# A change to a kernel

A Trainium2 kernel in Tile for eight cores. Each change is traced through the code before it is run; then its result is given, and at the end why.

## The inputs

From the reference program:

~~~python
kernel_name = 'mk_sandwich_d1_jaxref_r4_36eee2'
~~~

The reference program's inputs, by name, type and shape, before any split over the cores:

~~~text
L0_attn_x: bfloat16 [4, 1024, 512]
L0_attn_w_qkv: bfloat16 [1536, 512]
L0_attn_b_qkv: bfloat16 [1536]
L0_attn_w_out: bfloat16 [512, 512]
L0_attn_b_out: bfloat16 [512]
L0_ffn_gate_w: bfloat16 [512, 1536]
L0_ffn_up_w: bfloat16 [512, 1536]
L0_ffn_down_w: bfloat16 [1536, 512]
L0_ffn_gate_scale: bfloat16 [1536]
L0_ffn_up_scale: bfloat16 [1536]
L0_ffn_down_scale: bfloat16 [512]
~~~

## The kernel

This version passes the check below.

~~~python
import math
from contextlib import ExitStack
import ml_dtypes
import numpy as np
import concourse.bass as bass
import concourse.tile as tile
from concourse import mybir
from concourse.libnrt import (
    PhysicalAddress,
    get_dma_mask_from_physical,
    logical_to_physical_core_id,
)
N_CORES = 8
FAST = 8
H = 16
CH = 128
D = 512
I = 1536
EPS = 1e-5
CORES = ("core_a", "core_b", "hbm")
BF = mybir.dt.bfloat16
F32 = mybir.dt.float32
ALU = mybir.AluOpType
ACT = mybir.ActivationFunctionType
E = mybir.EngineType
ENGINES = {E.PE, E.Activation, E.DVE, E.Pool, E.SP}
def input_shard_spec():
    return {
        "L0_attn_x": (("core_a", "core_b"), "hbm", None),
        "L0_ffn_gate_w": (CORES, None),
        "L0_ffn_up_w": (CORES, None),
        "L0_ffn_down_w": (CORES, None),
    }
def _tables():
    start = 2.0 ** (-(2.0 ** (-(math.log2(H) - 3))))
    slopes = np.array([start ** (i + 1) for i in range(H)], dtype=np.float32)
    lam = np.exp(-slopes).astype(np.float32)
    pos = np.arange(CH, dtype=np.float64)
    l64 = lam.astype(np.float64)
    diff = pos[None, :] - pos[:, None]
    dm = np.where(
        diff[None] >= 0, l64[:, None, None] ** np.maximum(diff, 0.0)[None], 0.0
    )
    dm = dm.reshape(4, 4, CH, CH).transpose(2, 1, 0, 3).reshape(CH, H * CH)
    head = np.arange(4)[None, :] * 4 + (np.arange(128) // 32)[:, None]
    decq = l64[head][:, :, None] ** (pos + 1.0)[None, None, :]
    deck = l64[None, :] ** (CH - 1.0 - pos)[:, None]
    lamc = l64[head] ** CH
    blk = (np.arange(128)[:, None] // 32 == np.arange(128)[None, :] // 32).astype(
        np.float64
    )
    powers = lamc[:, None, :] ** np.arange(4)[None, :, None]
    lamp = np.concatenate([powers, powers[:, ::-1]], axis=1).reshape(128, 32)
    later = deck[:, None, :] * l64[None, None, :] ** (CH * np.arange(3, 0, -1))[None, :, None]
    return dict(
        later=np.repeat(later, 32, axis=2).reshape(CH, 3 * D),
        ident=np.eye(128),
        dm=dm,
        decq=decq.reshape(128, 512),
        deck=np.repeat(deck, 32, axis=1),
        blk=blk,
        lamp=lamp,
    )
def kernel(tc, ins, outs):
    nc = tc.nc
    x_in = ins["L0_attn_x"]
    w_qkv, b_qkv = ins["L0_attn_w_qkv"], ins["L0_attn_b_qkv"]
    w_out, b_out = ins["L0_attn_w_out"], ins["L0_attn_b_out"]
    out = outs[0]
    T = _tables()
    bf = ml_dtypes.bfloat16
    tb = {
        k: nc.inline_tensor(T[k].astype(np.float32 if k == "lamp" else bf), name="tab_" + k)
        for k in T
    }
    groups = [list(range(N_CORES))]
    def target(arm, r):
        logical = arm.logical - arm.logical % 8 + r
        phys = logical_to_physical_core_id(logical, arm.node_id_4)
        pa = PhysicalAddress.from_phys(phys)
        return dict(
            pid=pa.pnc,
            routing_id=pa.rid,
            dma_engine_mask=get_dma_mask_from_physical(arm.pa.phys, phys),
        )
    with (
        tc.sbuf_pool(name="const", bufs=1) as cp,
        tc.sbuf_pool(name="act", bufs=1) as ap_,
        tc.sbuf_pool(name="work", bufs=3) as wp,
        tc.psum_pool(name="ps", bufs=8) as pp,
        tc.manual_schedule(engines=ENGINES),
        ExitStack() as stack,
    ):
        def w4k(name):
            return ap_.tile([128, 4, 512], BF, name=name, tag="w4k", bufs=9)
        x_sb = [cp.tile([128, 512], BF, name=f"x_sb{c}") for c in range(4)]
        ident = cp.tile([128, 128], BF, name="ident")
        dm = cp.tile([128, 4, 4, 128], BF, name="dm")
        decq = cp.tile([128, 4, 128], BF, name="decq")
        deck = cp.tile([128, 512], BF, name="deck")
        blk = cp.tile([128, 128], BF, name="blk")
        later = cp.tile([128, 3, 512], BF, name="later")
        lamp = cp.tile([128, 32], F32, name="lamp")
        woT = cp.tile([128, 4, 512], BF, name="woT")
        bv = cp.tile([128, 512], BF, name="bv")
        bo = cp.tile([128, 512], BF, name="bo")
        ones = cp.tile([128, 128], BF, name="ones")
        dsc = cp.tile([128, 768], BF, name="dsc")
        bqk = cp.tile([128, 8], BF, name="bqk")
        sraw = cp.tile([128, 1536], BF, name="sraw")
        mhalf = cp.tile([128, 2], F32, name="mhalf")
        heat = cp.tile([128, 512], BF, name="heat")
        zero = cp.tile([128, 128], BF, name="zero")
        warm = cp.tile([128, 1], F32, name="warm")
        sin = cp.tile([128, 128], BF, name="sin")
        sout = cp.tile([128, 128], BF, name="sout")
        wg = cp.tile([128, 4, 1536], BF, name="wg")
        wu = cp.tile([128, 4, 1536], BF, name="wu")
        wd = cp.tile([128, 8, 768], BF, name="wd")
        fraw = cp.tile([128, 1536], BF, name="fraw")
        draw = cp.tile([128, 768], BF, name="draw")
        fq = cp.tile([128, 12, 128], BF, name="fq")
        dq = cp.tile([128, 768], BF, name="dq")
        recv = cp.tile([128, 7, 4, 512], BF, name="recv")
        fin = [cp.tile([128, 512], BF, name=f"fin{c}") for c in range(4)]
        u_sb = [cp.tile([128, 512], BF, name=f"u_sb{c}") for c in range(4)]
        nm = [cp.tile([128, 1], F32, name=f"nm{c}") for c in range(4)]
        wraw = {i: w4k(f"wraw{i}") for i in (2, 1, 0, 3)}
        xv = x_in[0].rearrange("(c p) d -> p c d", p=128)
        nc.scalar.dma_start(out=ident[:], in_=tb["ident"][:])
        nc.gpsimd.memset(warm[:], 0.0)
        nc.gpsimd.memset(mhalf[:], -0.5)
        nc.scalar.activation(out=warm[:], in_=warm[:], func=ACT.Silu)
        for c in range(4):
            nc.sync.dma_start(out=x_sb[c][:], in_=xv[:, c, :])
        nc.vector.memset(heat[:], 0.0)
        hps = pp.tile([128, 512], F32, name="ps")
        for _ in range(10):
            nc.tensor.matmul(hps[:], lhsT=heat[:, 0:128], rhs=heat[:], start=True, stop=True)
        wqv = w_qkv.rearrange("(t p) d -> p t d", p=128)
        for i in (2, 1):
            nc.sync.dma_start(out=wraw[i][:], in_=wqv[:, 4 * i : 4 * i + 4, :])
        nc.scalar.dma_start(
            out=bqk[:], in_=b_qkv[0:1024].rearrange("(g p) -> p g", p=128)
        )
        nc.scalar.dma_start(out=bv[:], in_=b_qkv[1024:1536].partition_broadcast(128))
        nc.scalar.dma_start(out=deck[:], in_=tb["deck"][:])
        nc.sync.dma_start(out=fraw[0:64, :], in_=ins["L0_ffn_gate_w"][:, :])
        nc.sync.dma_start(out=fraw[64:128, :], in_=ins["L0_ffn_up_w"][:, :])
        nc.sync.dma_start(
            out=draw[:],
            in_=ins["L0_ffn_down_w"][:, :].flatten().rearrange("(q c) -> q c", c=768),
        )
        nc.sync.dma_start(
            out=sraw[0:64, :], in_=ins["L0_ffn_gate_scale"][:].partition_broadcast(64)
        )
        nc.sync.dma_start(
            out=sraw[64:128, :], in_=ins["L0_ffn_up_scale"][:].partition_broadcast(64)
        )
        nc.sync.dma_start(out=wraw[0][:], in_=wqv[:, 0:4, :])
        nc.sync.dma_start(out=lamp[:], in_=tb["lamp"][:])
        nc.sync.dma_start(out=blk[:], in_=tb["blk"][:])
        nc.sync.dma_start(out=later[:].rearrange("p c d -> p (c d)"), in_=tb["later"][:])
        nc.sync.dma_start(out=decq[:].rearrange("p g c -> p (g c)"), in_=tb["decq"][:])
        nc.sync.dma_start(out=wraw[3][:], in_=w_out.rearrange("(t p) d -> p t d", p=128))
        nc.sync.dma_start(out=dm[:].rearrange("p j g c -> p (j g c)"), in_=tb["dm"][:])
        nc.gpsimd.memset(bo[:], 0.0)
        nc.gpsimd.memset(zero[:], 0.0)
        nc.gpsimd.memset(ones[:], 1.0)
        nc.sync.dma_start(out=bo[0:1, :], in_=b_out[:].rearrange("(o d) -> o d", o=1))
        ds = ins["L0_ffn_down_scale"]
        dsv = dsc[:].rearrange("(a two) c -> a two c", two=2)
        nc.sync.dma_start(out=dsv[:, 0, 0:512], in_=ds[:].partition_broadcast(64))
        nc.sync.dma_start(out=dsv[:, 0, 512:768], in_=ds[0:256].partition_broadcast(64))
        nc.sync.dma_start(out=dsv[:, 1, 0:256], in_=ds[256:512].partition_broadcast(64))
        nc.sync.dma_start(out=dsv[:, 1, 256:768], in_=ds[:].partition_broadcast(64))
        def small(name, n=1):
            return wp.tile([128, n], F32, name=name, bufs=8)
        def moments(*srcs):
            k = len(srcs)
            st, mv, ve, rs = small(f"st{k}", 6 * k), small("mv", 2), small("ve"), small("rs")
            for i, src in enumerate(srcs):
                nc.vector.bn_stats(out=st[:, 6 * i : 6 * i + 6], in_=src)
            nc.vector.bn_aggr(out=mv[:], in_=st[:])
            nc.vector.tensor_scalar(
                out=ve[:], in0=mv[:, 1:2], scalar1=EPS, scalar2=None, op0=ALU.add
            )
            nc.gpsimd.tensor_tensor(out=rs[:], in0=ve[:], in1=mhalf[:, 0:1], op=ALU.pow)
            return mv[:, 0:1], rs[:, 0:1], mv[:, 1:2]
        def neg_shift(dst, mean, rs):
            nc.gpsimd.tensor_scalar(
                out=dst, in0=mean, scalar1=rs, scalar2=-1.0, op0=ALU.mult, op1=ALU.mult
            )
        def bank(dt=F32, shape=None):
            return pp.tile(shape or [128, 512], dt, name="ps")
        tk = [slice(c * 128, c * 128 + 128) for c in range(4)]
        def w_block(i, k2, copy=nc.scalar.copy):
            ps = bank(BF, [128, 2, 512])
            for kk in range(2):
                kt = 2 * k2 + kk
                for t in range(4):
                    nc.tensor.transpose(
                        ps[:, kk, tk[t]], wraw[i][:, t, tk[kt]], ident[:],
                    )
            dst = woT if i == 3 else wT[i]
            copy(out=dst[:, 2 * k2 : 2 * k2 + 2, :], in_=ps[:])
        xT = w4k("xT")
        def x_norm(c, m):
            xn = wp.tile([128, 512], BF, name="xn", bufs=4)
            nc.vector.tensor_scalar(
                out=xn[:], in0=x_sb[c][:], scalar1=m[0], scalar2=m[1],
                op0=ALU.subtract, op1=ALU.mult,
            )
            return xn
        def x_block(c, xn):
            ps = bank(BF, [128, 4, 128])
            for kt in range(4):
                nc.tensor.transpose(ps[:, kt, :], xn[:, tk[kt]], ident[:])
            nc.scalar.copy(out=xT[:, :, tk[c]], in_=ps[:])
        wT = {i: w4k(f"wT{i}") for i in (1, 2, 0)}
        def stats_pair(cs):
            mv = cp.tile([128, 4], F32, name=f"mvx{cs[0]}")
            sts = []
            for c in cs:
                sts.append(small("st", 6))
                nc.vector.bn_stats(out=sts[-1][:], in_=x_sb[c][:])
            return mv, sts
        vx = []
        def rstd_pair(mv, sts):
            ve, rs = cp.tile([128, 2], F32, name=f"vx{len(vx)}"), small("rs2", 2)
            vx.extend((mv[:, 2 * i : 2 * i + 1], ve[:, i : i + 1]) for i in range(2))
            for i in range(2):
                nc.vector.bn_aggr(out=mv[:, 2 * i : 2 * i + 2], in_=sts[i][:])
            nc.vector.tensor_scalar(
                out=ve[:], in0=mv[:].rearrange("p (i k) -> p i k", k=2)[:, :, 1],
                scalar1=EPS, scalar2=None, op0=ALU.add,
            )
            nc.gpsimd.tensor_tensor(out=rs[:], in0=ve[:], in1=mhalf[:], op=ALU.pow)
            return [(mv[:, 2 * i : 2 * i + 1], rs[:, i : i + 1]) for i in range(2)]
        xn = {}
        pa = rstd_pair(*stats_pair((0, 1)))
        pb = rstd_pair(*stats_pair((2, 3)))
        for c in range(4):
            xn[c] = x_norm(c, (pa + pb)[c])
        w_block(2, 0)
        x_block(0, xn[0])
        x_block(1, xn[1])
        w_block(2, 1, nc.vector.tensor_copy)
        x_block(2, xn[2])
        x_block(3, xn[3])
        cc = stack.enter_context(
            tc.collective(
                replica_groups=groups,
                shared_outs=[wg[:], wu[:], wd[:], sin[:], recv[:]],
                sems=11,
            )
        )
        U16 = mybir.dt.uint16
        class Quant:
            def __init__(self, raw, n):
                self.raw, self.n = raw, n
                self.m = wp.tile([128, n], BF, name="qm", bufs=3)
                self.b = wp.tile([128, n], BF, name="qb", bufs=1)
                self.t = wp.tile([128, n], F32, name="qt", bufs=2)
            def a(self):
                nc.vector.tensor_scalar(
                    out=self.m[:].bitcast(U16), in0=self.raw.bitcast(U16), scalar1=0x7FFF,
                    scalar2=None, op0=ALU.bitwise_and,
                )
                nc.vector.tensor_scalar(
                    out=self.b[:], in0=self.m[:], scalar1=464.0, scalar2=3.402e38,
                    op0=ALU.is_gt, op1=ALU.mult,
                )
                nc.vector.tensor_tensor(
                    out=self.m[:], in0=self.m[:], in1=self.b[:], op=ALU.max
                )
                nc.vector.tensor_scalar(
                    out=self.m[:], in0=self.m[:], scalar1=1.5 * 2.0**-6, scalar2=2.0**20,
                    op0=ALU.max, op1=ALU.mult,
                )
            def t_(self, eng):
                eng.tensor_tensor(
                    out=self.t[:], in0=self.m[:], in1=self.raw, op=ALU.add
                )
            def r(self, dst, f, eng):
                eng.tensor_tensor(
                    out=dst, in0=f(self.t[:]), in1=f(self.m[:]), op=ALU.subtract
                )
        def fview(a):
            return a.rearrange("q (p t) -> q t p", t=12)
        def f_scale(h):
            p = slice(64 * h, 64 * h + 64)
            nc.gpsimd.tensor_tensor(
                out=fq[:, :, p], in0=fq[:, :, p],
                in1=sraw[:, 768 * h : 768 * h + 768].rearrange("q (p t) -> q t p", t=12),
                op=ALU.mult,
            )
        def gather(k, dst, src, kk):
            inc = cc.remote_dma_broadcast_einops(
                dst, src, remote_sem=cc.sems[k],
                repeat="R (p k) c -> S (R p) k c", sizes=dict(p=16, k=kk),
            )
            cc.wait_inc(cc.sems[k], inc, acquire=[dst])
        def gather_gate_up():
            for h in range(2):
                for w, dst in enumerate((wg, wu)):
                    gather(
                        (w, 9 + w)[h], dst[:, :, 768 * h : 768 * h + 768],
                        fq[64 * w : 64 * w + 64, 6 * h : 6 * h + 6, :].rearrange(
                            "q t p -> q (t p)"
                        ), 4,
                    )
        dqs = cp.tile([128, 768], BF, name="dqs")
        v_sb = w4k("v_sb")
        vd = w4k("vd")
        def v_block(c):
            ps = bank()
            for kt in range(4):
                nc.tensor.matmul(
                    ps[:], lhsT=xT[:, kt, tk[c]], rhs=wT[2][:, kt, :],
                    start=kt == 0, stop=kt == 3,
                )
            return ps
        def v_evict(c, ps):
            nc.vector.tensor_tensor(out=v_sb[:, c, :], in0=ps[:], in1=bv[:], op=ALU.add)
        def v_decay(c):
            nc.vector.tensor_tensor(out=vd[:, c, :], in0=v_sb[:, c, :], in1=deck[:], op=ALU.mult)
        def proj_T(dst, wt, bias, g, lo, hi):
            ps = bank()
            for kt in range(4):
                nc.tensor.matmul(
                    ps[:, 0 : hi - lo], lhsT=wt[:, kt, tk[g]], rhs=xT[:, kt, lo:hi],
                    start=kt == 0, stop=kt == 3,
                )
            nc.scalar.activation(
                out=dst[:, g, lo:hi], in_=ps[:, 0 : hi - lo], func=ACT.Identity,
                bias=bias[:, g : g + 1],
            )
        kd = w4k("kd")
        kdp = {}
        def kd_block(c):
            kdp[c] = bank(BF, [128, 4, 128])
            for g in range(4):
                nc.tensor.transpose(kdp[c][:, g, :], kT[:, g, tk[c]], ident[:])
        def kd_evict(c, copy):
            copy(out=kd[:, c, :], in_=kdp[c][:].rearrange("p g d -> p (g d)"))
        def kv_block(c, ps):
            for g in range(4):
                for j in range(4):
                    h = slice(g * 128 + 32 * j, g * 128 + 32 * j + 32)
                    nc.tensor.matmul(
                        ps[32 * j : 32 * j + 32, c % 3 * 128 + 32 * g : c % 3 * 128 + 32 * g + 32],
                        lhsT=kd[:, c, h], rhs=vd[:, c, h], start=True, stop=True,
                        skip_group_check=True, tile_position=(0, 32 * j),
                    )
        def lam_view(c0, c1):
            n = c1 - c0
            return lamp[:, 4 * c0 : 4 * c1].unsqueeze(2).to_broadcast([128, 4 * n, 32])
        def by32(a):
            return a.rearrange("p (n d) -> p n d", d=32)
        kvs = cp.tile([128, 384], F32, name="kvs")
        L = [None, kvs[:, 0:128]] + [cp.tile([128, 128], F32, name=f"L{c}")[:] for c in (2, 3)]
        vl = [wp.tile([128, 512], BF, name="xn", bufs=4) for c in range(3)]
        def v_later(c):
            nc.vector.tensor_tensor(
                out=vl[c][:], in0=v_sb[:, c, :], in1=later[:, c, :], op=ALU.mult
            )
        def carry_block(ps):
            for c in range(4):
                for g in range(4):
                    for j in range(4):
                        h = slice(g * 128 + 32 * j, g * 128 + 32 * j + 32)
                        nc.tensor.matmul(
                            ps[32 * j : 32 * j + 32, 32 * g : 32 * g + 32],
                            lhsT=kd[:, c, h], rhs=vd[:, 3, h] if c == 3 else vl[c][:, h],
                            start=c == 0 and g == 0, stop=c == 3,
                            skip_group_check=True, tile_position=(0, 32 * j),
                        )
        def local_states():
            for c in (2, 3):
                nc.gpsimd.tensor_tensor(
                    out=by32(L[c]), in0=by32(L[c - 1]), in1=lam_view(1, 2), op=ALU.mult
                )
                nc.gpsimd.tensor_tensor(
                    out=L[c], in0=L[c], in1=kvs[:, 128 * c - 128 : 128 * c], op=ALU.add
                )
        tS = [sin[:]] + [cp.tile([128, 128], BF, name=f"tS{c}")[:] for c in (1, 2, 3)]
        def mix_state(c):
            nc.gpsimd.tensor_tensor(
                out=by32(tS[c]), in0=by32(sin[:]), in1=lam_view(c, c + 1), op=ALU.mult
            )
            nc.gpsimd.tensor_tensor(out=tS[c], in0=tS[c], in1=L[c], op=ALU.add)
        kT = w4k("kT")
        q0 = Quant(fraw[:, 0:768], 768)
        q1 = Quant(fraw[:, 768:1536], 768)
        qT = w4k("qT")
        qd = w4k("qd")
        qD = Quant(draw[:], 768)
        def q_half(h, g0=0, g1=4):
            for g in range(g0, g1):
                proj_T(qT, wT[0], bqk[:, 0:4], g, 256 * h, 256 * h + 256)
        def k_proj(g):
            proj_T(kT, wT[1], bqk[:, 4:8], g, 0, 512)
        def q_decay(h):
            nc.vector.tensor_tensor(
                out=qd[:, :, 256 * h : 256 * h + 256].rearrange("p g (c t) -> p g c t", t=128),
                in0=qT[:, :, 256 * h : 256 * h + 256].rearrange("p g (c t) -> p g c t", t=128),
                in1=decq[:].unsqueeze(2).to_broadcast([128, 4, 2, 128]),
                op=ALU.mult,
            )
        S = w4k("S")
        sc, sm, aT = {}, {}, {}
        def flat(a):
            return a.rearrange("p g c -> p (g c)")
        def state(c):
            nc.vector.tensor_tensor(
                out=S[:, c, :].rearrange("p (g j d) -> p g j d", g=4, d=32),
                in0=by32(tS[c]).unsqueeze(2).to_broadcast([128, 4, 4, 32]),
                in1=by32(blk[:]).unsqueeze(1).to_broadcast([128, 4, 4, 32]),
                op=ALU.mult,
            )
        def scores(c):
            sc[c] = [bank() for _ in range(4)]
            for g in range(4):
                for j in range(4):
                    pr = slice(32 * j, 32 * j + 32)
                    nc.tensor.matmul(
                        sc[c][j][:, tk[g]], lhsT=kT[pr, g, tk[c]], rhs=qT[pr, g, tk[c]],
                        start=True, stop=True,
                    )
        def pre_mask(c, pool_js=(3,), act_js=(2,)):
            sm[c] = [wp.tile([128, 4, 128], BF, name="sm", bufs=8) for j in range(4)]
            for j in act_js + pool_js:
                nc.scalar.copy(out=flat(sm[c][j][:]), in_=sc[c][j][:])
        def mask_pool(c, js=(3,)):
            for j in js:
                nc.gpsimd.tensor_tensor(
                    out=sm[c][j][:], in0=sm[c][j][:], in1=dm[:, j], op=ALU.mult
                )
        def mask(c, js, direct=True):
            for j in js:
                s = sm[c][j][:]
                nc.vector.tensor_tensor(
                    out=s, in1=dm[:, j], op=ALU.mult,
                    in0=sc[c][j][:].rearrange("p (g t) -> p g t", t=128) if direct else s,
                )
        aps = {}
        def av_intra(c):
            ps = aps[c] = bank()
            for g in range(4):
                for j in range(4):
                    pr = slice(32 * j, 32 * j + 32)
                    nc.tensor.matmul(
                        ps[pr, tk[g]],
                        lhsT=v_sb[:, c, g * 128 + 32 * j : g * 128 + 32 * j + 32],
                        rhs=sm[c][j][:, g, :], start=g == 0, stop=False,
                        skip_group_check=True, tile_position=(0, 32 * j),
                    )
        def av_inter(c):
            ps = aps[c]
            for g in range(4):
                nc.tensor.matmul(
                    ps[:, tk[g]], lhsT=S[:, c, tk[g]], rhs=qd[:, g, tk[c]], start=False,
                    stop=True, skip_group_check=True,
                )
            aT[c] = wp.tile([128, 4, 128], BF, name="aT")
            nc.scalar.copy(out=aT[c][:].rearrange("p g t -> p (g t)"), in_=ps[:])
        def av(c):
            av_intra(c)
            av_inter(c)
        yps = {}
        def out_proj(c):
            yps[c] = bank()
            nc.tensor.matmul(yps[c][:], lhsT=ones[:], rhs=bo[:], start=True, stop=False)
            for g in range(4):
                nc.tensor.matmul(
                    yps[c][:], lhsT=aT[c][:, g, :], rhs=woT[:, g, :], start=False, stop=g == 3,
                )
        m1, m2, x2 = {}, {}, {}
        cov, mu, vy = {}, {}, {}
        def res_a(c):
            m1[c] = moments(yps[c][:])
            junk = wp.tile([128, 512], BF, name="junk", bufs=1)
            cov[c] = small("cov")
            nc.vector.scalar_tensor_tensor(
                out=junk[:], in0=yps[c][:], scalar=m1[c][0], in1=x_sb[c][:],
                op0=ALU.subtract, op1=ALU.mult, accum_out=cov[c][:],
            )
        def res_b(c):
            my, rs, vary = m1[c]
            t, ve, mu[c], rs2 = small("t"), small("ve"), small("mu"), small("rs")
            nc.vector.tensor_scalar(
                out=cov[c][:], in0=cov[c][:], scalar1=2.0 / D, scalar2=None, op0=ALU.mult
            )
            nc.vector.tensor_scalar(
                out=t[:], in0=vary, scalar1=rs, scalar2=cov[c][:, 0:1],
                op0=ALU.mult, op1=ALU.add,
            )
            nc.vector.tensor_scalar(
                out=mu[c][:], in0=my, scalar1=rs, scalar2=vx[c][0], op0=ALU.mult, op1=ALU.add
            )
            nc.vector.tensor_scalar(
                out=ve[:], in0=t[:], scalar1=rs, scalar2=vx[c][1], op0=ALU.mult, op1=ALU.add
            )
            nc.gpsimd.tensor_tensor(out=rs2[:], in0=ve[:], in1=mhalf[:, 0:1], op=ALU.pow)
            nc.vector.scalar_tensor_tensor(
                out=u_sb[c][:], in0=yps[c][:], scalar=rs, in1=x_sb[c][:],
                op0=ALU.mult, op1=ALU.add,
            )
            neg_shift(nm[c][:], my, rs)
            m2[c] = (mu[c][:, 0:1], rs2[:, 0:1])
        def res_c(c):
            x2[c] = wp.tile([128, 512], BF, name="x2")
            nc.vector.tensor_scalar(
                out=x2[c][:], in0=u_sb[c][:], scalar1=m2[c][0], scalar2=m2[c][1],
                op0=ALU.subtract, op1=ALU.mult,
            )
        SEGS = [slice(c * 128, c * 128 + 128) for c in range(4)]
        seg_of = [0, 1, 2, 3]
        x2T = [
            cp.tile([128, 4, s.stop - s.start], BF, name=f"x2T{i}") for i, s in enumerate(SEGS)
        ]
        def x2_block(c):
            s = seg_of[c]
            ps = bank(BF, [128, 4, 128])
            for kt in range(4):
                nc.tensor.transpose(
                    ps[:, kt, :], x2[c][:].rearrange("q (p k) -> q k p", k=4)[:, kt, :], ident[:]
                )
            o = c * 128 - SEGS[s].start
            nc.scalar.copy(out=x2T[s][:, :, o : o + 128], in_=ps[:])
        fT = [
            cp.tile([128, 12, s.stop - s.start], BF, name=f"fT{i}") for i, s in enumerate(SEGS)
        ]
        pending = []
        def gate_up(s, t2):
            flush()
            n = SEGS[s].stop - SEGS[s].start
            pg, pu = bank(), bank()
            for ps, w in ((pg, wg), (pu, wu)):
                for i in range(2):
                    t = 2 * t2 + i
                    for kt in range(4):
                        nc.tensor.matmul(
                            ps[:, i * n : i * n + n], lhsT=w[:, kt, t * 128 : t * 128 + 128],
                            rhs=x2T[s][:, kt, :], start=kt == 0, stop=kt == 3,
                        )
            gsl = wp.tile([128, 512], BF, name="gsl")
            nc.scalar.activation(out=gsl[:, 0 : 2 * n], in_=pg[:, 0 : 2 * n], func=ACT.Silu)
            pending.append((s, t2, n, pu, gsl))
        def flush():
            while pending:
                s, t2, n, pu, gsl = pending.pop()
                nc.vector.tensor_tensor(
                    out=fT[s][:, 2 * t2 : 2 * t2 + 2, :].rearrange("p i n -> p (i n)"),
                    in0=pu[:, 0 : 2 * n], in1=gsl[:, 0 : 2 * n], op=ALU.mult,
                )
        wdv = wd[:].rearrange("p k c -> p (k c)").rearrange("p (t d) -> p t d", d=512)
        ov = out.rearrange("b (h c p) d -> (b h) c p d", h=2, p=128)
        def down(c, cols=((0, 512),)):
            o = c * 128 - SEGS[seg_of[c]].start
            parts = []
            for lo, hi in cols:
                ps = bank()
                for t in range(12):
                    nc.tensor.matmul(
                        ps[:, 0 : hi - lo], lhsT=fT[seg_of[c]][:, t, o : o + 128],
                        rhs=wdv[:, t, lo:hi], start=t == 0, stop=t == 11,
                    )
                parts.append((lo, hi, ps))
            return parts
        def final(c, parts):
            n = len(parts)
            mean, rs, _ = moments(*[ps[:, 0 : hi - lo] for lo, hi, ps in parts])
            sh = small("sh")
            nc.gpsimd.tensor_scalar(
                out=sh[:], in0=mean, scalar1=rs, scalar2=nm[c][:, 0:1],
                op0=ALU.mult, op1=ALU.subtract,
            )
            f = wp.tile([128, 512], F32, name="f", bufs=2)
            for lo, hi, ps in parts:
                nc.vector.scalar_tensor_tensor(
                    out=f[:, lo:hi], in0=ps[:, 0 : hi - lo], scalar=rs, in1=u_sb[c][:, lo:hi],
                    op0=ALU.mult, op1=ALU.add,
                )
            nc.vector.tensor_scalar(
                out=fin[c][:], in0=f[:], scalar1=sh[:, 0:1], scalar2=None, op0=ALU.subtract
            )
        def send(c):
            last = c == 3
            for arm in tc.SwitchCoreId([E.Pool, E.SP], n=128):
                r = arm.logical % 8
                if r:
                    to = target(arm, 0)
                    wide = bin(to["dma_engine_mask"]).count("1") == 16
                    cc.remote_dma(
                        recv[:, r - 1, c, :], fin[c][:],
                        remote_sem=cc.sems[FAST if last and wide else 4 + c], **to,
                    )
                else:
                    nc.sync.dma_start(out=ov[0, c], in_=fin[c][:])
                    size = [bin(target(arm, s)["dma_engine_mask"]).count("1") for s in range(1, 8)]
                    sets = [(4 + c, list(range(1, 8)))]
                    if last:
                        near = [s for s in range(1, 8) if size[s - 1] == 16]
                        far = [s for s in range(1, 8) if size[s - 1] != 16]
                        sets = [(FAST, near), (4 + c, far)]
                    for sem, ranks in sets:
                        runs = []
                        for s in ranks:
                            if runs and runs[-1][1] == s:
                                runs[-1][1] = s + 1
                            else:
                                runs.append([s, s + 1])
                        if not ranks:
                            continue
                        cc.wait_inc(
                            cc.sems[sem], sum(size[s - 1] for s in ranks),
                            acquire=[recv[:, lo - 1 : hi - 1, c, :] for lo, hi in runs],
                        )
                        for lo, hi in runs:
                            nc.sync.dma_start(
                                out=ov[lo:hi, c].rearrange("r p d -> p r d"),
                                in_=recv[:, lo - 1 : hi - 1, c, :],
                            )
        q0.a()
        v_evict(0, v_block(0))
        w_block(1, 0)
        w_block(1, 1)
        q0.t_(nc.gpsimd)
        q0.r(fq[:, :, 0:64], fview, nc.gpsimd)
        v_evict(1, v_block(1))
        v_decay(0)
        q1.a()
        q1.t_(nc.gpsimd)
        v_evict(2, v_block(2))
        v_decay(1)
        v_evict(3, v_block(3))
        v_decay(2)
        v_decay(3)
        f_scale(0)
        for c in range(3):
            v_later(c)
        qD.a()
        k_proj(0)
        w_block(0, 0)
        k_proj(1)
        w_block(0, 1)
        k_proj(2)
        k_proj(3)
        q1.r(fq[:, :, 64:128], fview, nc.vector)
        f_scale(1)
        q_half(0, 0, 2)
        for c in range(4):
            kd_block(c)
            kd_evict(c, nc.vector.tensor_copy)
        q_half(0, 2, 4)
        kva, kvb = bank(), bank()
        carry_block(kvb)
        for c in range(3):
            kv_block(c, kva)
        scores(0)
        nc.vector.tensor_copy(out=sout[:], in_=kvb[:, 0:128])
        pre_mask(0)
        w_block(3, 0)
        w_block(3, 1)
        for arm in tc.SwitchCoreId([E.Pool], n=128):
            r = arm.logical % 8
            cc.remote_dma(
                sin[:], (zero if r % 2 else sout)[:], remote_sem=cc.sems[3],
                **target(arm, r ^ 1),
            )
        cc.wait_inc(cc.sems[3], 16, acquire=[sin[:]])
        mask_pool(0)
        gather_gate_up()
        mask(0, (0, 1))
        scores(1)
        nc.scalar.copy(out=kvs[:], in_=kva[:, 0:384])
        pre_mask(1, (3,), ())
        mix_state(1)
        mask_pool(1)
        mask(0, (2,), False)
        q_decay(0)
        av_intra(0)
        state(0)
        av_inter(0)
        mask(1, (0, 1, 2))
        out_proj(0)
        state(1)
        local_states()
        av_intra(1)
        av_inter(1)
        res_a(0)
        out_proj(1)
        q_half(1)
        res_b(0)
        res_a(1)
        res_c(0)
        x2_block(0)
        scores(2)
        res_b(1)
        gate_up(0, 0)
        pre_mask(2, (2, 3), (0,))
        mix_state(2)
        mask_pool(2, (2, 3))
        mix_state(3)
        q_decay(1)
        res_c(1)
        state(2)
        gate_up(0, 1)
        x2_block(1)
        mask(2, (1,))
        mask(2, (0,), False)
        gate_up(0, 2)
        scores(3)
        pre_mask(3, (2, 3), (0,))
        state(3)
        av(2)
        mask_pool(3, (2, 3))
        gate_up(0, 3)
        mask(3, (1,))
        out_proj(2)
        mask(3, (0,), False)
        gate_up(0, 4)
        av(3)
        res_a(2)
        gate_up(0, 5)
        out_proj(3)
        res_b(2)
        gate_up(1, 0)
        res_a(3)
        gate_up(1, 1)
        res_c(2)
        res_b(3)
        gate_up(1, 2)
        x2_block(2)
        qD.t_(nc.vector)
        qD.r(dqs[:], lambda a: a, nc.gpsimd)
        gate_up(1, 3)
        res_c(3)
        gate_up(1, 4)
        nc.vector.tensor_tensor(out=dqs[:], in0=dqs[:], in1=dsc[:], op=ALU.mult)
        gather(2, wd[:], dqs[:], 8)
        gate_up(1, 5)
        x2_block(3)
        for t in range(6):
            gate_up(2, t)
        ps = down(0)
        flush()
        final(0, ps)
        send(0)
        ps = down(1)
        final(1, ps)
        send(1)
        ps = down(2)
        final(2, ps)
        for t in range(6):
            gate_up(3, t)
        send(2)
        flush()
        ps = down(3, ((0, 384), (384, 512)))
        final(3, ps)
        send(3)
~~~

## The check

Each version is built for the chip and then run in the instruction-level simulator with its race detector on. The run must end, and the outputs must be finite and agree with the reference within bounds. A version can fail by a data race, a semaphore race, a deadlock, NaN or inf, wrong values, a read of memory that it has not written, or a refusal by the build. The simulator fills memory that was never written with NaN and refuses most reads of bytes that still belong to an earlier tile. Tile gives a tile its slot at its first write; tiles of one tag take their slots in the order in which the code first writes them, while other ready work may be reordered; a deadlock over slots is found when the kernel is built.

## Change 1, to the kernel above

~~~diff
--- before.py
+++ after.py
@@ -107,8 +107,8 @@
         ones = cp.tile([128, 128], BF, name="ones")
         dsc = cp.tile([128, 768], BF, name="dsc")
         bqk = cp.tile([128, 8], BF, name="bqk")
-        sraw = cp.tile([128, 1536], BF, name="sraw")
-        mhalf = cp.tile([128, 2], F32, name="mhalf")
+        sraw = cp.tile([128, 24], BF, name="sraw")
+        fs = cp.tile([128, 24], F32, name="fs")
         heat = cp.tile([128, 512], BF, name="heat")
         zero = cp.tile([128, 128], BF, name="zero")
         warm = cp.tile([128, 1], F32, name="warm")
@@ -129,22 +129,20 @@
         xv = x_in[0].rearrange("(c p) d -> p c d", p=128)
         nc.scalar.dma_start(out=ident[:], in_=tb["ident"][:])
         nc.gpsimd.memset(warm[:], 0.0)
-        nc.gpsimd.memset(mhalf[:], -0.5)
         nc.scalar.activation(out=warm[:], in_=warm[:], func=ACT.Silu)
-        for c in range(4):
+        for c in range(2):
             nc.sync.dma_start(out=x_sb[c][:], in_=xv[:, c, :])
         nc.vector.memset(heat[:], 0.0)
         hps = pp.tile([128, 512], F32, name="ps")
         for _ in range(10):
             nc.tensor.matmul(hps[:], lhsT=heat[:, 0:128], rhs=heat[:], start=True, stop=True)
         wqv = w_qkv.rearrange("(t p) d -> p t d", p=128)
-        for i in (2, 1):
-            nc.sync.dma_start(out=wraw[i][:], in_=wqv[:, 4 * i : 4 * i + 4, :])
-        nc.scalar.dma_start(
-            out=bqk[:], in_=b_qkv[0:1024].rearrange("(g p) -> p g", p=128)
-        )
-        nc.scalar.dma_start(out=bv[:], in_=b_qkv[1024:1536].partition_broadcast(128))
-        nc.scalar.dma_start(out=deck[:], in_=tb["deck"][:])
+        nc.sync.dma_start(out=wraw[2][:], in_=wqv[:, 8:12, :])
+        for c in (2, 3):
+            nc.sync.dma_start(out=x_sb[c][:], in_=xv[:, c, :])
+        nc.sync.dma_start(out=wraw[1][:], in_=wqv[:, 4:8, :])
+        nc.sync.dma_start(out=bv[:], in_=b_qkv[1024:1536].partition_broadcast(128))
+        nc.sync.dma_start(out=deck[:], in_=tb["deck"][:])
         nc.sync.dma_start(out=fraw[0:64, :], in_=ins["L0_ffn_gate_w"][:, :])
         nc.sync.dma_start(out=fraw[64:128, :], in_=ins["L0_ffn_up_w"][:, :])
         nc.sync.dma_start(
@@ -152,12 +150,14 @@
             in_=ins["L0_ffn_down_w"][:, :].flatten().rearrange("(q c) -> q c", c=768),
         )
         nc.sync.dma_start(
-            out=sraw[0:64, :], in_=ins["L0_ffn_gate_scale"][:].partition_broadcast(64)
-        )
-        nc.sync.dma_start(
-            out=sraw[64:128, :], in_=ins["L0_ffn_up_scale"][:].partition_broadcast(64)
+            out=bqk[:], in_=b_qkv[0:1024].rearrange("(g p) -> p g", p=128)
         )
         nc.sync.dma_start(out=wraw[0][:], in_=wqv[:, 0:4, :])
+        for k, n in enumerate(("gate", "up")):
+            nc.sync.dma_start(
+                out=sraw[:, 12 * k : 12 * k + 12],
+                in_=ins[f"L0_ffn_{n}_scale"].rearrange("(p t) -> p t", t=12),
+            )
         nc.sync.dma_start(out=lamp[:], in_=tb["lamp"][:])
         nc.sync.dma_start(out=blk[:], in_=tb["blk"][:])
         nc.sync.dma_start(out=later[:].rearrange("p c d -> p (c d)"), in_=tb["later"][:])
@@ -178,14 +178,13 @@
             return wp.tile([128, n], F32, name=name, bufs=8)
         def moments(*srcs):
             k = len(srcs)
-            st, mv, ve, rs = small(f"st{k}", 6 * k), small("mv", 2), small("ve"), small("rs")
+            st, mv, rs = small(f"st{k}", 6 * k), small("mv", 2), small("rs")
             for i, src in enumerate(srcs):
                 nc.vector.bn_stats(out=st[:, 6 * i : 6 * i + 6], in_=src)
             nc.vector.bn_aggr(out=mv[:], in_=st[:])
-            nc.vector.tensor_scalar(
-                out=ve[:], in0=mv[:, 1:2], scalar1=EPS, scalar2=None, op0=ALU.add
-            )
-            nc.gpsimd.tensor_tensor(out=rs[:], in0=ve[:], in1=mhalf[:, 0:1], op=ALU.pow)
+            nc.gpsimd.tensor_scalar(
+                out=rs[:], in0=mv[:, 1:2], scalar1=EPS, scalar2=-0.5, op0=ALU.add, op1=ALU.pow
+            )
             return mv[:, 0:1], rs[:, 0:1], mv[:, 1:2]
         def neg_shift(dst, mean, rs):
             nc.gpsimd.tensor_scalar(
@@ -231,23 +230,25 @@
             vx.extend((mv[:, 2 * i : 2 * i + 1], ve[:, i : i + 1]) for i in range(2))
             for i in range(2):
                 nc.vector.bn_aggr(out=mv[:, 2 * i : 2 * i + 2], in_=sts[i][:])
-            nc.vector.tensor_scalar(
-                out=ve[:], in0=mv[:].rearrange("p (i k) -> p i k", k=2)[:, :, 1],
-                scalar1=EPS, scalar2=None, op0=ALU.add,
-            )
-            nc.gpsimd.tensor_tensor(out=rs[:], in0=ve[:], in1=mhalf[:], op=ALU.pow)
+            var = mv[:].rearrange("p (i k) -> p i k", k=2)[:, :, 1]
+            nc.gpsimd.tensor_scalar(
+                out=rs[:], in0=var, scalar1=EPS, scalar2=-0.5, op0=ALU.add, op1=ALU.pow
+            )
+            nc.gpsimd.tensor_scalar(
+                out=ve[:], in0=var, scalar1=EPS, scalar2=None, op0=ALU.add
+            )
             return [(mv[:, 2 * i : 2 * i + 1], rs[:, i : i + 1]) for i in range(2)]
         xn = {}
         pa = rstd_pair(*stats_pair((0, 1)))
-        pb = rstd_pair(*stats_pair((2, 3)))
-        for c in range(4):
-            xn[c] = x_norm(c, (pa + pb)[c])
+        for c in range(2):
+            xn[c] = x_norm(c, pa[c])
         w_block(2, 0)
         x_block(0, xn[0])
+        w_block(2, 1, nc.vector.tensor_copy)
         x_block(1, xn[1])
-        w_block(2, 1, nc.vector.tensor_copy)
-        x_block(2, xn[2])
-        x_block(3, xn[3])
+        pb = rstd_pair(*stats_pair((2, 3)))
+        for c in (2, 3):
+            xn[c] = x_norm(c, pb[c - 2])
         cc = stack.enter_context(
             tc.collective(
                 replica_groups=groups,
@@ -288,13 +289,6 @@
                 )
         def fview(a):
             return a.rearrange("q (p t) -> q t p", t=12)
-        def f_scale(h):
-            p = slice(64 * h, 64 * h + 64)
-            nc.gpsimd.tensor_tensor(
-                out=fq[:, :, p], in0=fq[:, :, p],
-                in1=sraw[:, 768 * h : 768 * h + 768].rearrange("q (p t) -> q t p", t=12),
-                op=ALU.mult,
-            )
         def gather(k, dst, src, kk):
             inc = cc.remote_dma_broadcast_einops(
                 dst, src, remote_sem=cc.sems[k],
@@ -401,12 +395,14 @@
                 proj_T(qT, wT[0], bqk[:, 0:4], g, 256 * h, 256 * h + 256)
         def k_proj(g):
             proj_T(kT, wT[1], bqk[:, 4:8], g, 0, 512)
-        def q_decay(h):
-            nc.vector.tensor_tensor(
-                out=qd[:, :, 256 * h : 256 * h + 256].rearrange("p g (c t) -> p g c t", t=128),
-                in0=qT[:, :, 256 * h : 256 * h + 256].rearrange("p g (c t) -> p g c t", t=128),
-                in1=decq[:].unsqueeze(2).to_broadcast([128, 4, 2, 128]),
-                op=ALU.mult,
+        def q_decay(h, g0, g1, eng=nc.vector):
+            def view(t):
+                return t[:, g0:g1, 256 * h : 256 * h + 256].rearrange(
+                    "p g (c t) -> p g c t", t=128
+                )
+            eng.tensor_tensor(
+                out=view(qd), in0=view(qT), op=ALU.mult,
+                in1=decq[:, g0:g1].unsqueeze(2).to_broadcast([128, g1 - g0, 2, 128]),
             )
         S = w4k("S")
         sc, sm, aT = {}, {}, {}
@@ -430,7 +426,7 @@
                     )
         def pre_mask(c, pool_js=(3,), act_js=(2,)):
             sm[c] = [wp.tile([128, 4, 128], BF, name="sm", bufs=8) for j in range(4)]
-            for j in act_js + pool_js:
+            for j in pool_js + act_js:
                 nc.scalar.copy(out=flat(sm[c][j][:]), in_=sc[c][j][:])
         def mask_pool(c, js=(3,)):
             for j in js:
@@ -464,7 +460,11 @@
                     stop=True, skip_group_check=True,
                 )
             aT[c] = wp.tile([128, 4, 128], BF, name="aT")
-            nc.scalar.copy(out=aT[c][:].rearrange("p g t -> p (g t)"), in_=ps[:])
+            if c == 0:
+                nc.scalar.copy(out=flat(aT[c][:, 0:2, :]), in_=ps[:, 0:256])
+                nc.vector.tensor_copy(out=flat(aT[c][:, 2:4, :]), in_=ps[:, 256:512])
+            else:
+                nc.scalar.copy(out=flat(aT[c][:]), in_=ps[:])
         def av(c):
             av_intra(c)
             av_inter(c)
@@ -477,38 +477,43 @@
                     yps[c][:], lhsT=aT[c][:, g, :], rhs=woT[:, g, :], start=False, stop=g == 3,
                 )
         m1, m2, x2 = {}, {}, {}
-        cov, mu, vy = {}, {}, {}
+        cov, mu, vr = {}, {}, {}
         def res_a(c):
             m1[c] = moments(yps[c][:])
             junk = wp.tile([128, 512], BF, name="junk", bufs=1)
-            cov[c] = small("cov")
+            my, rs, vary = m1[c]
+            cov[c], vr[c], mu[c] = small("cov"), small("vr"), small("mu")
+            nc.gpsimd.tensor_tensor(out=vr[c][:], in0=vary, in1=rs, op=ALU.mult)
+            nc.gpsimd.tensor_scalar(
+                out=mu[c][:], in0=my, scalar1=rs, scalar2=vx[c][0], op0=ALU.mult, op1=ALU.add
+            )
             nc.vector.scalar_tensor_tensor(
-                out=junk[:], in0=yps[c][:], scalar=m1[c][0], in1=x_sb[c][:],
+                out=junk[:], in0=yps[c][:], scalar=my, in1=x_sb[c][:],
                 op0=ALU.subtract, op1=ALU.mult, accum_out=cov[c][:],
             )
         def res_b(c):
             my, rs, vary = m1[c]
-            t, ve, mu[c], rs2 = small("t"), small("ve"), small("mu"), small("rs")
-            nc.vector.tensor_scalar(
-                out=cov[c][:], in0=cov[c][:], scalar1=2.0 / D, scalar2=None, op0=ALU.mult
-            )
-            nc.vector.tensor_scalar(
-                out=t[:], in0=vary, scalar1=rs, scalar2=cov[c][:, 0:1],
+            t, ve, rs2 = small("t"), small("ve"), small("rs")
+            nc.vector.scalar_tensor_tensor(
+                out=t[:], in0=cov[c][:], scalar=2.0 / D, in1=vr[c][:],
                 op0=ALU.mult, op1=ALU.add,
-            )
-            nc.vector.tensor_scalar(
-                out=mu[c][:], in0=my, scalar1=rs, scalar2=vx[c][0], op0=ALU.mult, op1=ALU.add
             )
             nc.vector.tensor_scalar(
                 out=ve[:], in0=t[:], scalar1=rs, scalar2=vx[c][1], op0=ALU.mult, op1=ALU.add
             )
-            nc.gpsimd.tensor_tensor(out=rs2[:], in0=ve[:], in1=mhalf[:, 0:1], op=ALU.pow)
+            nc.gpsimd.tensor_scalar(
+                out=rs2[:], in0=ve[:], scalar1=EPS, scalar2=-0.5, op0=ALU.max, op1=ALU.pow
+            )
             nc.vector.scalar_tensor_tensor(
                 out=u_sb[c][:], in0=yps[c][:], scalar=rs, in1=x_sb[c][:],
                 op0=ALU.mult, op1=ALU.add,
             )
-            neg_shift(nm[c][:], my, rs)
             m2[c] = (mu[c][:, 0:1], rs2[:, 0:1])
+        def res_d(c):
+            neg_shift(nm[c][:], m1[c][0], m1[c][1])
+            nc.gpsimd.tensor_scalar(
+                out=u_sb[c][:], in0=u_sb[c][:], scalar1=nm[c][:, 0:1], scalar2=None, op0=ALU.add
+            )
         def res_c(c):
             x2[c] = wp.tile([128, 512], BF, name="x2")
             nc.vector.tensor_scalar(
@@ -528,7 +533,8 @@
                     ps[:, kt, :], x2[c][:].rearrange("q (p k) -> q k p", k=4)[:, kt, :], ident[:]
                 )
             o = c * 128 - SEGS[s].start
-            nc.scalar.copy(out=x2T[s][:, :, o : o + 128], in_=ps[:])
+            nc.scalar.copy(out=x2T[s][:, 0:2, o : o + 128], in_=ps[:, 0:2, :])
+            nc.vector.tensor_copy(out=x2T[s][:, 2:4, o : o + 128], in_=ps[:, 2:4, :])
         fT = [
             cp.tile([128, 12, s.stop - s.start], BF, name=f"fT{i}") for i, s in enumerate(SEGS)
         ]
@@ -546,16 +552,23 @@
                             rhs=x2T[s][:, kt, :], start=kt == 0, stop=kt == 3,
                         )
             gsl = wp.tile([128, 512], BF, name="gsl")
-            nc.scalar.activation(out=gsl[:, 0 : 2 * n], in_=pg[:, 0 : 2 * n], func=ACT.Silu)
+            for i in range(2):
+                nc.scalar.activation(
+                    out=gsl[:, i * n : i * n + n], in_=pg[:, i * n : i * n + n],
+                    func=ACT.Silu, scale=fs[:, 2 * t2 + i : 2 * t2 + i + 1],
+                )
             pending.append((s, t2, n, pu, gsl))
         def flush():
             while pending:
                 s, t2, n, pu, gsl = pending.pop()
-                nc.vector.tensor_tensor(
-                    out=fT[s][:, 2 * t2 : 2 * t2 + 2, :].rearrange("p i n -> p (i n)"),
-                    in0=pu[:, 0 : 2 * n], in1=gsl[:, 0 : 2 * n], op=ALU.mult,
-                )
+                for i in range(2):
+                    nc.vector.scalar_tensor_tensor(
+                        out=fT[s][:, 2 * t2 + i, :], in0=pu[:, i * n : i * n + n],
+                        scalar=fs[:, 12 + 2 * t2 + i : 13 + 2 * t2 + i],
+                        in1=gsl[:, i * n : i * n + n], op0=ALU.mult, op1=ALU.mult,
+                    )
         wdv = wd[:].rearrange("p k c -> p (k c)").rearrange("p (t d) -> p t d", d=512)
+        COLS = [((0, 512),)] * 3 + [((0, 256), (256, 512))]
         ov = out.rearrange("b (h c p) d -> (b h) c p d", h=2, p=128)
         def down(c, cols=((0, 512),)):
             o = c * 128 - SEGS[seg_of[c]].start
@@ -572,73 +585,58 @@
         def final(c, parts):
             n = len(parts)
             mean, rs, _ = moments(*[ps[:, 0 : hi - lo] for lo, hi, ps in parts])
-            sh = small("sh")
-            nc.gpsimd.tensor_scalar(
-                out=sh[:], in0=mean, scalar1=rs, scalar2=nm[c][:, 0:1],
-                op0=ALU.mult, op1=ALU.subtract,
-            )
             f = wp.tile([128, 512], F32, name="f", bufs=2)
             for lo, hi, ps in parts:
+                nc.vector.tensor_scalar(
+                    out=f[:, lo:hi], in0=ps[:, 0 : hi - lo], scalar1=mean, scalar2=None,
+                    op0=ALU.subtract,
+                )
+            for lo, hi in COLS[c]:
                 nc.vector.scalar_tensor_tensor(
-                    out=f[:, lo:hi], in0=ps[:, 0 : hi - lo], scalar=rs, in1=u_sb[c][:, lo:hi],
+                    out=fin[c][:, lo:hi], in0=f[:, lo:hi], scalar=rs, in1=u_sb[c][:, lo:hi],
                     op0=ALU.mult, op1=ALU.add,
                 )
-            nc.vector.tensor_scalar(
-                out=fin[c][:], in0=f[:], scalar1=sh[:, 0:1], scalar2=None, op0=ALU.subtract
-            )
         def send(c):
-            last = c == 3
+            cols = list(zip(COLS[c], (4 + c, FAST)))
             for arm in tc.SwitchCoreId([E.Pool, E.SP], n=128):
                 r = arm.logical % 8
                 if r:
                     to = target(arm, 0)
-                    wide = bin(to["dma_engine_mask"]).count("1") == 16
-                    cc.remote_dma(
-                        recv[:, r - 1, c, :], fin[c][:],
-                        remote_sem=cc.sems[FAST if last and wide else 4 + c], **to,
-                    )
+                    for (lo, hi), sem in cols:
+                        cc.remote_dma(
+                            recv[:, r - 1, c, lo:hi], fin[c][:, lo:hi],
+                            remote_sem=cc.sems[sem], **to,
+                        )
                 else:
                     nc.sync.dma_start(out=ov[0, c], in_=fin[c][:])
                     size = [bin(target(arm, s)["dma_engine_mask"]).count("1") for s in range(1, 8)]
-                    sets = [(4 + c, list(range(1, 8)))]
-                    if last:
-                        near = [s for s in range(1, 8) if size[s - 1] == 16]
-                        far = [s for s in range(1, 8) if size[s - 1] != 16]
-                        sets = [(FAST, near), (4 + c, far)]
-                    for sem, ranks in sets:
-                        runs = []
-                        for s in ranks:
-                            if runs and runs[-1][1] == s:
-                                runs[-1][1] = s + 1
-                            else:
-                                runs.append([s, s + 1])
-                        if not ranks:
-                            continue
+                    for (lo, hi), sem in cols:
                         cc.wait_inc(
-                            cc.sems[sem], sum(size[s - 1] for s in ranks),
-                            acquire=[recv[:, lo - 1 : hi - 1, c, :] for lo, hi in runs],
+                            cc.sems[sem], sum(size), acquire=[recv[:, :, c, lo:hi]]
                         )
-                        for lo, hi in runs:
-                            nc.sync.dma_start(
-                                out=ov[lo:hi, c].rearrange("r p d -> p r d"),
-                                in_=recv[:, lo - 1 : hi - 1, c, :],
-                            )
+                        nc.sync.dma_start(
+                            out=ov[1:8, c, :, lo:hi].rearrange("r p d -> p r d"),
+                            in_=recv[:, :, c, lo:hi],
+                        )
+        v0 = v_block(0)
+        v1 = v_block(1)
+        v_evict(0, v0)
+        v_evict(1, v1)
+        w_block(1, 0)
+        x_block(2, xn[2])
+        x_block(3, xn[3])
         q0.a()
-        v_evict(0, v_block(0))
-        w_block(1, 0)
-        w_block(1, 1)
         q0.t_(nc.gpsimd)
         q0.r(fq[:, :, 0:64], fview, nc.gpsimd)
-        v_evict(1, v_block(1))
         v_decay(0)
         q1.a()
         q1.t_(nc.gpsimd)
         v_evict(2, v_block(2))
         v_decay(1)
+        w_block(1, 1)
         v_evict(3, v_block(3))
         v_decay(2)
         v_decay(3)
-        f_scale(0)
         for c in range(3):
             v_later(c)
         qD.a()
@@ -648,19 +646,20 @@
         w_block(0, 1)
         k_proj(2)
         k_proj(3)
-        q1.r(fq[:, :, 64:128], fview, nc.vector)
-        f_scale(1)
+        nc.gpsimd.tensor_copy(out=fs[:], in_=sraw[:])
         q_half(0, 0, 2)
         for c in range(4):
             kd_block(c)
-            kd_evict(c, nc.vector.tensor_copy)
-        q_half(0, 2, 4)
+            kd_evict(c, nc.scalar.copy if c % 2 else nc.vector.tensor_copy)
+        q1.r(fq[:, :, 64:128], fview, nc.vector)
         kva, kvb = bank(), bank()
         carry_block(kvb)
         for c in range(3):
             kv_block(c, kva)
+        q_half(0, 2, 4)
         scores(0)
         nc.vector.tensor_copy(out=sout[:], in_=kvb[:, 0:128])
+        q_decay(0, 0, 2)
         pre_mask(0)
         w_block(3, 0)
         w_block(3, 1)
@@ -671,31 +670,32 @@
                 **target(arm, r ^ 1),
             )
         cc.wait_inc(cc.sems[3], 16, acquire=[sin[:]])
+        q_decay(0, 2, 4, nc.gpsimd)
+        gather_gate_up()
         mask_pool(0)
-        gather_gate_up()
         mask(0, (0, 1))
         scores(1)
-        nc.scalar.copy(out=kvs[:], in_=kva[:, 0:384])
-        pre_mask(1, (3,), ())
-        mix_state(1)
-        mask_pool(1)
         mask(0, (2,), False)
-        q_decay(0)
         av_intra(0)
         state(0)
         av_inter(0)
+        pre_mask(1, (3,), ())
+        nc.scalar.copy(out=kvs[:], in_=kva[:, 0:384])
+        mix_state(1)
+        mask_pool(1)
         mask(1, (0, 1, 2))
         out_proj(0)
         state(1)
         local_states()
+        q_half(1, 0, 1)
         av_intra(1)
         av_inter(1)
         res_a(0)
         out_proj(1)
-        q_half(1)
+        q_half(1, 1, 4)
         res_b(0)
+        res_c(0)
         res_a(1)
-        res_c(0)
         x2_block(0)
         scores(2)
         res_b(1)
@@ -704,7 +704,7 @@
         mix_state(2)
         mask_pool(2, (2, 3))
         mix_state(3)
-        q_decay(1)
+        q_decay(1, 0, 4)
         res_c(1)
         state(2)
         gate_up(0, 1)
@@ -743,6 +743,8 @@
         gather(2, wd[:], dqs[:], 8)
         gate_up(1, 5)
         x2_block(3)
+        for c in range(4):
+            res_d(c)
         for t in range(6):
             gate_up(2, t)
         ps = down(0)
~~~

### Trace

1. The diff, in order.
- `sraw` shrinks to [128, 24]; `fs` [128, 24] F32 is new; `mhalf` and its memset go.
- Input DMAs are reordered and moved to sync. The two scales load as `"(p t) -> p t"`.
- `moments` and `rstd_pair` use Pool add/pow. The x pairs split, with `x_block(2)` and `x_block(3)` moved past the collective.
- `f_scale` goes; `q_decay` takes g ranges and an engine; `pre_mask` copies in another order.
- The copies out of `av_inter(0)` and `x2_block` are split over ACT and DVE.
- `res_a/b` are regrouped; `res_d` is new and rewrites `u_sb`.
- `gate_up` and `flush` apply `fs`; `final` subtracts the mean first; `COLS` is new; `send` uses columns and sems 4+c and 8.
- The main sequence is reordered; this touches tags `ps`, `w4k`, `xn`, `sm`, `rs`, `mv`.

2. Does any read of removed names remain? The `mhalf` readers were `moments`, `rstd_pair` and `res_b`, and all three now use an immediate -0.5. Both `f_scale` calls are deleted. `sh` is gone with its only reader. Nothing dangles.

3. Is the new scale the same number? `fview` gives block t, position p, the channel 12p+t. `lhsT=w[:, kt, t * 128 : ...]` puts that channel on output partition p. `sraw[p, 12k+t]` holds scale[12p+t], and `fs` is its F32 copy. First trip t2=0, i=0: gate column 0, up column 12. Middle t2=3, i=1: 7 and 19. Last t2=5, i=1: 11 and 23 (slice 23:24). The old code scaled column 12p+t before the matmul; scaling the output row is equal by linearity, and Silu takes `scale*in`, as the Trainium skill's ScalarE page states. `fs` is written by `nc.gpsimd.tensor_copy(out=fs[:], in_=sraw[:])` well before `gate_up(0, 0)`. Both column halves of `sraw` are loaded, 12 each.

4. Norm statistics. `rs = (var+EPS)^-0.5` on Pool reads SBUF `mv`, never PSUM. `ve` still holds var+EPS for `vx`. `rstd_pair` runs for (0,1), then (2,3), so `vx[c]` stays indexed by c. In `res_b`, t = cov·2/D + vary·rs; ve = t·rs + vx1 = vary·rs² + 2cov·rs/D + varx + EPS, the old expression. The `max` with EPS changes nothing, unless cancellation took the value below EPS.

5. Does the in-place `u_sb` spoil a reader? `res_c` subtracts mu = my·rs + mean_x from the unshifted u. Its last call, `res_c(3)`, stands before `gate_up(1, 4)`; `res_d` comes after `x2_block(3)`. `final` gives (ps-mean)·rs + u + nm, where the old code gave ps·rs + u - (mean·rs - nm). These agree apart from one bf16 rounding of u.

6. Do `m1[c]` slots survive until `res_d`? Tag `rs`, bufs=8: four from `res_a` through `moments`, four from `res_b`, exactly 8. The ninth is `final(0)`'s `moments`, after all four `res_d` calls. `mv` has four, and its fifth is also in `final(0)`. `cov`, `vr`, `mu`, `t` and `ve` have four each. No wait runs backwards.

7. `w4k`, 9 slots: wraw2, wraw1, wraw0, wraw3, wT2, xT, v_sb, wT1, vd fill nine. kT is tenth and needs a free slot: wraw2 ended at `w_block(2, 1)`. wT0 follows wraw1's end at `w_block(1, 1)`, which is now between `v_block(2)` and `v_block(3)`, still before. qT follows wT2, after `v_block(3)`; kd follows wraw0, after `w_block(0, 1)`. qd now comes at `q_decay(0, 0, 2)`: wT1 ended at `k_proj(3)`. S takes vd's or kd's slot after `kv_block`. All releases precede their demand.

8. PSUM, 8 banks. `v0` and `v1` are two live. At `scores(0)`: kva, kvb and four score banks, six, plus q_half transients evicted by ACT beforehand. `sout` frees kvb, `pre_mask(0)` frees two, and `w_block(3, …)` fits. At `scores(1)`: kva plus four, and `av_intra(0)` makes six; the now later `kvs` copy is not waited on by any of these. At `scores(2)`: yps1, four scores and perhaps the x2 bank, six. No ninth live bank arises.

9. ACT and DVE reading one bank: `nc.scalar.copy(... ps[:, 0:256])` beside `nc.vector.tensor_copy(... ps[:, 256:512])`, and likewise in `x2_block`. The Trainium skill's PSUM page warns that even read with read collides on one bank. Both reads go through one tile, and Tile orders any same-bank pair of two engines within a tensor, so the pair is serialized. `manual_schedule` fixes order and leaves the generated semaphores.

10. Reordered waits. `av_inter(0)` needs S[0], from `sin`, and qd for g 0..3: DVE wrote 0:2, Pool 2:4, both earlier. `q_half(0, 2, 4)` precedes `scores(0)`. Pool runs the sin exchange, `q_decay`, gather, then `mask_pool(0)`; the gather sources need `q1.r` on DVE, which stands before `carry_block`. `kvs` is copied before `mix_state(1)`, which reads it as L[1]. `q_half(1, 0, 1)` and `(1, 1, 4)` cover all g before `scores(2)` and `q_decay(1, 0, 4)`. `xn` has four slots; `vl` takes them after `x_block(0..2)` has been issued on PE. No cycle.

11. `send`. For c<3, `zip` stops after one pair: sem 4+c, columns 0:512. For c=3: (0:256, sem 7) and (256:512, sem 8). Ranks 1..7 each send once per pair; the wait is `sum(size)`, the same count as the old c<3 wait. Sems 0,1,9,10 (gate/up), 2 (wd) and 3 (sin) stay apart, within `sems=11`. Each sem has one set of senders and one wait. `recv[:, :, c, lo:hi]` and `ov[1:8, c, :, lo:hi]` match as p,r,d. Does a narrower row change the increment? The sin exchange moves 128 columns and waits for 16, so a narrow row still counts by engines.

12. `final(3)`: parts (0:384), (384:512) fill all of `f` before the `COLS` loop reads (0:256), (256:512); same engine, tracked tile. All new Pool operands are in SBUF; `flush` has one PSUM input, the SBUF `fs` scalar and `gsl`.

13. No fault was met. The riskiest access is the two-engine read of one bank in `x2_block` and `av_inter(0)`, closed by Tile's bank-level serialization; next is the long hold on `rs`, closed by the count of exactly 8 before `final(0)`. The forecast is a pass, with small doubt about builder checks on Pool `pow` with immediates.

Verdict before the run: it passes the check (chance of passing: 85 in 100).

### Result

The version was refused by the build.

~~~text
AssertionError: tensor_scalar on nc.gpsimd: op0=add and op1=pow must each be one of bypass, add, subtract, mult, max, min, is_equal, is_gt, is_ge, is_le, is_lt, the Pool engine's TENSOR_SCALAR op set (neuron-cc: NCC_IXCG966 "Instruction engine check failed (Pool)"; a bit-vector op pair is a Vector-engine-only form there, NCC_IBIR766). not_equal and the bit-vector ops run on nc.vector.tensor_scalar; divide, pow, mod and abs_max on neither engine's tensor_scalar
~~~

## Trying a fix

The build refuses `tensor_scalar` on `nc.gpsimd` with op0=add and op1=pow: pow is outside the Pool set, and the message says that `pow` runs on neither engine's `tensor_scalar`. Step 13 only doubted this form. The change removed `mhalf` and folded add and pow into one call in `moments` and in `rstd_pair`. `res_b` has the same slip with max and pow, which would be refused next. A repair that keeps `pow` on Pool has to supply the exponent as a tensor: the version that passed used `nc.gpsimd.tensor_tensor` with `op=ALU.pow` and `mhalf`. So `mhalf` and its memset return, and the three calls are split. The add and the max stay on Pool. `rs` and `rs2` are updated in place, which adds no tile to the eight-slot tags; `rstd_pair` raises its existing `ve` to the power.

~~~diff
--- before.py
+++ after.py
@@ -110,4 +110,5 @@
         sraw = cp.tile([128, 24], BF, name="sraw")
         fs = cp.tile([128, 24], F32, name="fs")
+        mhalf = cp.tile([128, 2], F32, name="mhalf")
         heat = cp.tile([128, 512], BF, name="heat")
         zero = cp.tile([128, 128], BF, name="zero")
@@ -130,4 +131,5 @@
         nc.scalar.dma_start(out=ident[:], in_=tb["ident"][:])
         nc.gpsimd.memset(warm[:], 0.0)
+        nc.gpsimd.memset(mhalf[:], -0.5)
         nc.scalar.activation(out=warm[:], in_=warm[:], func=ACT.Silu)
         for c in range(2):
@@ -184,6 +186,7 @@
             nc.vector.bn_aggr(out=mv[:], in_=st[:])
             nc.gpsimd.tensor_scalar(
-                out=rs[:], in0=mv[:, 1:2], scalar1=EPS, scalar2=-0.5, op0=ALU.add, op1=ALU.pow
-            )
+                out=rs[:], in0=mv[:, 1:2], scalar1=EPS, scalar2=None, op0=ALU.add
+            )
+            nc.gpsimd.tensor_tensor(out=rs[:], in0=rs[:], in1=mhalf[:, 0:1], op=ALU.pow)
             return mv[:, 0:1], rs[:, 0:1], mv[:, 1:2]
         def neg_shift(dst, mean, rs):
@@ -233,9 +236,7 @@
             var = mv[:].rearrange("p (i k) -> p i k", k=2)[:, :, 1]
             nc.gpsimd.tensor_scalar(
-                out=rs[:], in0=var, scalar1=EPS, scalar2=-0.5, op0=ALU.add, op1=ALU.pow
-            )
-            nc.gpsimd.tensor_scalar(
                 out=ve[:], in0=var, scalar1=EPS, scalar2=None, op0=ALU.add
             )
+            nc.gpsimd.tensor_tensor(out=rs[:], in0=ve[:], in1=mhalf[:], op=ALU.pow)
             return [(mv[:, 2 * i : 2 * i + 1], rs[:, i : i + 1]) for i in range(2)]
         xn = {}
@@ -503,6 +504,7 @@
             )
             nc.gpsimd.tensor_scalar(
-                out=rs2[:], in0=ve[:], scalar1=EPS, scalar2=-0.5, op0=ALU.max, op1=ALU.pow
-            )
+                out=rs2[:], in0=ve[:], scalar1=EPS, scalar2=None, op0=ALU.max
+            )
+            nc.gpsimd.tensor_tensor(out=rs2[:], in0=rs2[:], in1=mhalf[:, 0:1], op=ALU.pow)
             nc.vector.scalar_tensor_tensor(
                 out=u_sb[c][:], in0=yps[c][:], scalar=rs, in1=x_sb[c][:],
~~~

No `tensor_scalar` carries pow any more, and the remaining Pool pairs use only add, max and mult. The pow calls have the form that passed before. `mhalf` costs 32 bytes per partition, far less than the shrunken `sraw` returned. The `rs` tag still holds exactly eight tiles until `final(0)`, and the in-place updates keep each partition on its own Pool core. The risk left is a second fault that the early refusal hid, in the reordered sequence or the column sends. Chance of passing: 82 in 100.

The patched version passed the check.

The run confirms that the patched build is accepted and that the rest of change 1 passes; it was not run on a chip. The patch cures the fault. It gives up the fused add-and-power and max-and-power calls and the removal of `mhalf`. The add and max could also stand on `nc.vector.tensor_scalar`, where the first kernel had the adds. No run tested the three splits apart.

## Why change 1 failed

The deciding rule comes from the message: each op of a Pool `tensor_scalar` must belong to the set that it prints, whatever memory the operands lie in. Before the change the power was a Pool `tensor_tensor` whose exponent came from `mhalf`, and the Pool `tensor_scalar` calls used only `mult` and `subtract`, so these lines never broke that rule.

On a chip. The build refuses this version, so no program exists and nothing reaches a chip.

The trace in hindsight. Step 4 went wrong. It worked through `rs = (var+EPS)^-0.5` as algebra and asked only whether the operand was in SBUF ("never PSUM"). It took for granted that an op legal in Pool `tensor_tensor` is legal in Pool `tensor_scalar`. Step 12 again looked at memory alone with "All new Pool operands are in SBUF". Step 2 took the removal of `mhalf` as a matter of dangling names only.

Step 13 did name "Pool `pow` with immediates" as a small doubt, without testing it. Its "No fault was met" and its forecast of a pass were wrong.

The printed code gave a sign: the original filled a whole tile with -0.5 just to pass the exponent as a tensor, and spent a separate add on DVE. That hinted at an op restriction, though the set itself appears only in the message. The patched version passed, so the rest of the change held in the check.

To carry over. When a change adds a `tensor_scalar` on Pool or moves an op into one, check each op that it names against the op set of that instruction on that engine, as well as the operands' memory. `pow` in particular is refused in `tensor_scalar` on both Pool and Vector.
